# A change to a kernel

A Trainium2 kernel in raw Bass. Each change is traced through the code before it is run; then its result is given, and at the end why.

## The inputs

From the reference program:

~~~python
kernel_name = 'mk_cond_resid_d2_seqx_r2_36115d'
_drawn_inputs = setup_inputs
def setup_inputs(seed: int=0):
    np.random.seed(seed)
    _w = jnp.asarray
    def _rec_inputs():
        import jax
        import jax.numpy as jnp
        _rk = jax.random.key(seed)
        x = -7.109e-05 + 0.9999 * jax.random.normal(jax.random.fold_in(_rk, 1), (32, 128, 1024), jnp.float32)
        _lenS = 128 - jax.random.randint(jax.random.fold_in(_rk, 7), (32,), 0, max(1, 128 // 4) + 1, jnp.int32)
        _lenS2 = 128 - jax.random.randint(jax.random.fold_in(_rk, 8), (32,), 0, max(1, 128 // 4) + 1, jnp.int32)
        itok_B_1_198 = jax.random.randint(jax.random.fold_in(_rk, 11), (32,), 1, 199, jnp.int32)
        cond_1 = jax.random.uniform(jax.random.fold_in(_rk, 12), (32, 1), jnp.float32, 0.0, 1.37214)
        return (x, itok_B_1_198, cond_1)
    x, itok_B_1_198, cond_1 = _rec_inputs()
    def _L0_cond_setup():
        import jax, jax.numpy as jnp
        import numpy as np
        B, C, T = (128, 128, 1024)
        S, D = (200, 128)
        key = jax.random.key(seed)
        k1, k2, k3 = jax.random.split(key, 3)
        x = jax.random.normal(k1, (B, C, T), dtype=jnp.float32)
        conditions = jax.random.randint(k2, (B,), 0, S, dtype=jnp.int64)
        weights = jax.random.normal(k3, (S, C, D), dtype=jnp.float32) / jnp.sqrt(jnp.float32(C))
        return {'x': x, 'conditions': conditions, 'weights': weights}
    _L0_cond_all = _L0_cond_setup()
    _L0_cond_in = {k: v for k, v in _L0_cond_all.items() if k in ('weights',)}
    del _L0_cond_all
    def _L1_cond_setup():
        import jax, jax.numpy as jnp
        import numpy as np
        B, S, D_MODEL, NHEAD = (4, 1024, 1024, 16)
        HEAD_DIM = D_MODEL // NHEAD
        key = jax.random.key(seed)
        ks = jax.random.split(key, 6)
        scale = 1.0 / np.sqrt(D_MODEL)
        return {'hidden_states': jax.random.normal(ks[0], (B, S, D_MODEL), dtype=jnp.float32), 'attention_precision': jax.random.uniform(ks[1], (B, 1, 1), dtype=jnp.float32, minval=0.5, maxval=2.0), 'Wq': jax.random.normal(ks[2], (D_MODEL, D_MODEL), dtype=jnp.float32) * scale, 'Wk': jax.random.normal(ks[3], (D_MODEL, D_MODEL), dtype=jnp.float32) * scale, 'Wv': jax.random.normal(ks[4], (D_MODEL, D_MODEL), dtype=jnp.float32) * scale, 'Wo': jax.random.normal(ks[5], (D_MODEL, D_MODEL), dtype=jnp.float32) * scale}
    _L1_cond_all = _L1_cond_setup()
    _L1_cond_in = {k: v for k, v in _L1_cond_all.items() if k in ('Wq', 'Wk', 'Wv', 'Wo')}
    del _L1_cond_all
    return {'x': x, 'itok_B_1_198': itok_B_1_198, 'cond_1': cond_1, 'L0_cond_weights': _L0_cond_in['weights'], 'L1_cond_Wq': _L1_cond_in['Wq'], 'L1_cond_Wk': _L1_cond_in['Wk'], 'L1_cond_Wv': _L1_cond_in['Wv'], 'L1_cond_Wo': _L1_cond_in['Wo']}
def setup_inputs(seed=0):
    import zlib
    import numpy as np
    out = dict(_drawn_inputs(seed))
    spreads = {}
    factors = {}
    for name, (base, spread) in spreads.items():
        noise = np.random.default_rng([zlib.crc32(name.encode()), seed]).standard_normal(out[name].shape)
        drawn = base * np.exp(spread * noise) if base else spread * noise
        out[name] = jnp.asarray(drawn.astype(out[name].dtype))
    for name, factor in factors.items():
        out[name] = (out[name] * factor).astype(out[name].dtype)
    return out
~~~

## The kernel

This version passes the check below. Parts that the changes do not touch are left out, as marked.

~~~python
from contextlib import ExitStack
import numpy as np
import concourse.bass as bass
from concourse import mybir
B, S, D, H, HD = 32, 128, 1024, 16, 64
GB = 4
NG = B // GB
T = GB * S
DC = D // 128
NC = 4
NW = 200
NEG = -3.0e38
# ... lines 13 to 21 left out
NPAIR = (NG - 1) * GB // 2
T_OUT = T_PAIR + NPAIR * PAIR
# ... lines 24 to 30 left out
    def put(self, t, item):
        self.due.setdefault(round(t * TICK), []).append(item)
    def __call__(self, tick):
        return self.due.get(tick, ())
def cond_attention(nc, x, idx, cond, w0, wq, wk, wv, wo, mask_d, ident_d, out):
    f32, f32r, i32 = mybir.dt.float32, mybir.dt.float32r, mybir.dt.int32
    ACT, ALU, AX = mybir.ActivationFunctionType, mybir.AluOpType, mybir.AxisListType.X
    pe, act, dve, pool, sp = nc.tensor, nc.scalar, nc.vector, nc.gpsimd, nc.sync
# ... lines 39 to 48 left out
    with ExitStack() as ctx:
# ... lines 50 to 61 left out
        XH = [sb("XH0", [128, DC, T], f32r)]
        XL = [sb("XL0", [128, DC, T], f32r)]
        WSH, WSL = [None] * 7, [None] * 7
# ... lines 65 to 67 left out
        with ExitStack() as early:
            for n in range(3):
                slot(n, early)
            with nc.sbuf_tensor("t_W0a", [128, DC, 512], f32) as tile:
                W0 = [tile]
            slot(3, early)
        WH, WL, WX = [], [], []
# ... lines 75 to 79 left out
        with ExitStack() as early:
            slot(4, early)
            with nc.sbuf_tensor("t_W0b", [128, DC, 512], f32) as tile:
                W0.append(tile)
# ... lines 84 to 90 left out
        with nc.sbuf_tensor("t_VV0", [128, GB, 8, 128], f32r) as tile:
            VV = [tile]
        VH = [sb("VH0", [128, GB, 512], f32r)]
        with nc.sbuf_tensor("t_R1", [128, 2, D], f32) as tile:
            R1 = tile
        VL = [sb("VL0", [128, GB, 512], f32r)]
# ... lines 97 to 125 left out
        WEH = sb("WEH", [128, 4, 512], f32r)
# ... lines 127 to 130 left out
        WEL = sb("WEL", [128, 4, 512], f32r)
# ... lines 132 to 150 left out
        PJ = [pb(f"PJ{n}") for n in range(3)]
        SC = [pb("SC0"), pb("SC1")]
        PV2 = ctx.enter_context(nc.psum_tensor("p_PV", [128, 2, 512], f32))
# ... lines 154 to 178 left out
        dve_ix, dve_beta, pool_z = sem("index"), sem("beta"), sem("zeroed")
# ... lines 180 to 182 left out
        l_wv = [sem(f"load_wv_chunk{n}") for n in range(12)]
# ... lines 184 to 200 left out
        s_op = [sem(f"store_pair{n}") for n in range(2)]
        pool_S, act_A, dve_A = sem("pair_sum"), sem("pair_high"), sem("pair_low")
        pe_R, act_f, dve_c, pool_x = sem("product"), sem("first_product"), sem("gathered"), sem("x1_plus")
# ... lines 204 to 207 left out
        l0_load, l0_w, l0_wi, l0_wh, l0_wl, l0_xh, l0_xl, l0_a, l0_x1, l0_b, l0_X, l0_XL = (At() for _ in range(12))
        l0_back, l0_turn, x_high, x_low = (At() for _ in range(4))
        X_store, X_load, V_load, y_load, y_high, y_low = (At() for _ in range(6))
        order, bank_of, before = [], {}, {}
# ... lines 212 to 228 left out
        def plan_l0(bb, p):
            l0_wi.put(p - 2, bb)
# ... lines 231 to 243 left out
        def plan_l0_pair(bb, p):
            l0_load.put(p - (22 if bb == GB else 24), bb)
            l0_w.put(p - 32, bb)
            l0_wi.put(p - 13, bb)
            l0_wh.put(p - (9.75 if bb == GB else 6.25), bb)
            l0_wl.put(p - (9 if bb == GB else 5.5), bb)
            for h in range(2):
                q = p + 3 * h
                l0_xh.put(p + ((-12, -9.5) if bb == GB else (-9, -6.5))[h], (bb, h))
                l0_xl.put(p + ((-11, -8.5) if bb == GB else (-8, -5.5))[h], (bb, h))
                l0_a.put(q, (bb, h))
                l0_x1.put(q + 0.75, (bb, h))
                l0_b.put(q + 5, (bb, h))
                l0_X.put(q + (5.5, 5.75)[h], (bb, h))
                l0_XL.put(q + (7, 6.75)[h], (bb, h))
        def plan_l0_turned(bb, t, load, q, back, turn, high, low, xh_lead, wh_lead):
            l0_load.put(t + load, bb)
            l0_w.put(t + q - 32, bb)
            l0_wi.put(t + q - 10.5, bb)
            l0_wh.put(t + q - wh_lead, bb)
            l0_wl.put(t + q - wh_lead + 0.75, bb)
            l0_back.put(t + back, bb)
            for h in range(2):
                l0_xh.put(t + q - xh_lead + 2.5 * h, (bb, h))
                l0_xl.put(t + q - xh_lead + 1 + 2.5 * h, (bb, h))
                l0_a.put(t + q + 3 * h, (bb, h))
                l0_x1.put(t + q + 3 * h + 0.75, (bb, h))
# ... lines 271 to 277 stand in the diff
            l0_xh.put(-10 + h, (0, h))
            l0_xl.put(-9.5 + h, (0, h))
            l0_a.put(-5.5 + h, (0, h))
            l0_x1.put(-4 + h, (0, h))
            l0_b.put(-3 + h, (0, h))
            l0_X.put(-2 + 0.25 * h, (0, h))
            l0_XL.put(-1.5 + 0.25 * h, (0, h))
        for b in range(1, GB):
            plan_l0(b, 8 * b - 9)
        for p in range(2, NP):
            t = T_SEV + PAIR * (p - 2)
            for b in range(2):
                if turned_by_dve(2 * p + b):
                    plan_l0_turned(2 * p + b, t, *FIRST_TURNED.get(2 * p + b, TURNED[b]))
                else:
                    plan_l0_pair(2 * p + b, t - (30, 20)[b])
        T_load, T_add, T_high, T_low = At(), At(), At(), At()
        Z_add, S_high, S_low, r_at, g_at, P_at = (At() for _ in range(6))
        for c in range(4):
            T_load.put((10, 13, 30, 39)[c], c)
            for i in range(4):
                t = (24, 33, 42, 51)[c] + i
                T_add.put(t, (c, i))
                T_high.put(t + 1, (c, i))
                T_low.put(t + 2, (c, i))
        for p in range(2, NP):
            t = T_SEV + PAIR * (p - 2)
# ... lines 305 to 334 left out
        for j in range(NGRP):
            t0 = T_ATT + STEPS * j
            for c in range(NC):
                n = 4 * j + c
                for i, kind in enumerate("qk"):
                    block(kind, n)
                    for d in range(DC):
                        step_at.put(t0 + 16 * c + 8 * i + d, (kind, n, d))
                done = t0 + 16 * c + 8
                late = 2.5 if n else 0
                q_ev.put(done + late, n)
                ql_ev.put(done + late + 1, n)
                done += 8
                kh_ev.put(done + 0.25, n)
                kl_ev.put(done + 1, n)
                a = done + 5
                for u in range(GB):
                    k = u // 2
                    sc_at.put(a + k, GB * n + u)
                    mask_at.put(a + 1 + 2 * k, GB * n + u)
                    exp_at.put(a + (2, 3, 4, 5)[u], GB * n + u)
                move_at.put(a + 10, n)
                for k in range(2):
                    P = 2 * n + k
                    recip_at.put(a + 4 + 2 * k, P)
                    norm_at.put(a + 4.25 + 2 * k, P)
                    turn_at.put(a + 7.5 + 1.5 * k, P)
# ... lines 362 to 368 stand in the diff
                    other_at.put(v + 0.75, P)
                    own_at.put(own, P)
                    at_at.put(own + (3.25 if P == 2 * (4 * NGRP - 1) - 1 else 1.25), P)
            if j and j != NG:
                for i in range(8):
                    X_load.put(t0 - STEPS + ((25.5, 41.5)[i // 4] if j in (1, NG + 1) else (9.5, 25.5, 41.5)[i // 3]), (j, i))
            for k in range(2):
                V_load.put(t0 + ((-11, 2.75)[k] if j == 0 else -38.5 + 16 * k if j == NG else -6.5), (j, k))
            for u in range(GB):
                v_split.put(t0 + ((17, 19, 27.75, 28.75)[u] if j == 0 else 3.75 + u + 14 * (u // 2)), (j, u))
        t = T_ATT + STEPS * (NG - 1)
        for d, item in ((41.5, (2, 1)), (41.5, (2, 0)), (57.5, (3, 1)), (57.5, (2, 2)), (73.5, (3, 2)), (73.5, (3, 0))):
            W_load.put(t + d, item)
        W1_load = At()
        for n in range(2):
            W1_load.put(t + 9.5 + 16 * n, n)
        for b in range(GB):
            t = T_END + (-70.5, -54.5, -38.5, -22.5)[b]
            y_load.put(t, b)
            y_high.put(t + (11.75 if b == 0 else 10), b)
            y_low.put(t + 12.75, b)
        turns = [(b, half) for half in (1, 0) for b in range(GB)]
        x1_load = At()
        for o in range(N_OUT):
            x1_load.put(T_END + ((-4, -4, 8, 10)[o] if o < 4 else 30 + 4 * (o - 4)), o)
        SUM_PLACE = (0, 1, 3, 2)
# ... lines 395 to 418 left out
        for q in range(NPAIR):
# ... lines 420 to 460 left out
        XHP, XLP = ([t[:].rearrange("p d t -> p (d t)").rearrange("p (b d t) -> p b d t", b=2, d=DC) for t in ts] for ts in (XH, XL))
# ... lines 462 to 473 left out
        def wv_load(wi):
            return wi if wi < DC else DC + (wi - DC) // 2
        def wv_tile(wi):
            half, d = divmod(wi, DC)
            k, d = divmod(d, 4)
            high, low = ((WSH[(0, 2)[k]], WSL[(0, 2)[k]]) if half == 0 else (BH, BL) if k == 0 else (WSH[6], WSL[6]))
# ... lines 480 to 515 left out
        def v_operand(p, i):
            if i in (0, 2, 5):
                k, b = {0: (0, 0), 2: (1, 0), 5: (1, 1)}[i]
                return tuple(x_place(t, 2 * p + b, slice(4 * k, 4 * k + 4)) for t in (XHP, XLP))
# ... lines 520 to 524 left out
        def v_piece(n):
# ... lines 526 to 528 left out
            b, half = ((0, 0), (1, 1), (1, 0), (0, 1))[i]
            return 2 * (p + 2) + b, half
# ... lines 531 to 539 left out
        OPERAND = (0, 4, 1, 5, 3, 2, 6)
        def batches(q):
            b0 = GB * GROUP[NG + 1 + q // 2] + 2 * (q % 2)
            return b0, b0 + 1
# ... lines 544 to 591 left out
        def xp_loaded(q):
            return sum(16 if turned_by_dve(bb) else 64 for k in range(q % 2, q + 1, 2) for bb in batches(k))
        def x1_half(q, b, half):
            tile = R1[:, b, :] if q % 2 else xr[b][:]
            return tile[:, half * 512:(half + 1) * 512]
# ... lines 597 to 600 left out
        def wo_tile(k):
            tiles, half = {0: ((WH[0], WL[0]), 0), 1: ((VH[0], VL[0]), 0), 2: ((WH[0], WL[0]), 1), 3: ((WEH, WEL), 0),
                           4: ((WH[1], WL[1]), 0), 5: ((XH[0], XL[0]), 0), 6: ((WH[1], WL[1]), 1), 7: ((XH[0], XL[0]), 1)}[k]
            return tuple(t[:, 4 * half:4 * half + 4, :] for t in tiles)
# ... lines 605 to 615 left out
        def qk_piece(m):
            if m < 16:
                which, c, d = m // 2 % 2, m // 4, m % 2
                cols = slice(1024 * c + 512 * d, 1024 * c + 512 * d + 512)
                return tuple(t[which][:].rearrange("p d e -> p (d e)")[:, cols] for t in (WX, WH, WL))
# ... lines 621 to 638 left out
        def three(bank, lh, ll, rh, rl, first, last, goes_on=False):
            pe.matmul(bank, lh, rh, start=first, stop=False, skip_group_check=goes_on)
            pe.matmul(bank, lh, rl, start=False, stop=False, skip_group_check=goes_on)
            return pe.matmul(bank, ll, rh, start=False, stop=last, skip_group_check=goes_on)
        def pe_plain_v(n, d):
            half, b = divmod(n, GB)
            if d == 0:
                pe_wait_bank("v", n)
            if b == 0:
                pe.wait_ge(dve_w, 8 * half + d + 1)
            if half == 0 and d % 4 == 0:
                pe.wait_ge(dve_X, 2 * b + d // 4 + 1)
            wh_, wl_ = wv_tile(8 * half + d)
            mm = three(PJ[bank_of["v", n]][:], x_place(XHP, b, d), x_place(XLP, b, d), wh_, wl_, d == 0, d == DC - 1)
            if d == DC - 1:
                mm.then_inc(pe_v, 1)
        def pe_step(kind, item, d):
# ... lines 656 to 676 left out
            if item == 4 * NG:
                lh, ll = first_columns(XH, n)[:, d, :], first_columns(XL, n)[:, d, :]
            else:
                lh, ll = w_columns(WH[n])[:, c, d, :], w_columns(WL[n])[:, c, d, :]
            z = x_at_(j)
            mm = three(PJ[bank_of[kind, item]][:], lh, ll, x_chunk(XHP, z, d), x_chunk(XLP, z, d), d == 0, d == DC - 1)
            if d == DC - 1 and kind == "q":
                mm.then_inc(pe_q, 1)
            elif d == DC - 1:
                mm.then_inc(pe_k, 1)
# ... lines 687 to 705 left out
        def pe_v_step(p, i, d):
            if d == 0:
                pe_v_wait(p, i)
            lh, ll = v_operand(p, i)
            mm = three(v_bank(p, i)[:], lh[:, d], ll[:, d], WSH[i][:, d, :], WSL[i][:, d, :], i in (0, 1, 4) and d == 0, d == 3, i in (2, 3, 5, 6))
            if d == 3:
                mm.then_inc(pe_P, 1)
        def pe_scores(U):
            n, u = divmod(U, GB)
            cols = slice(u * 128, (u + 1) * 128)
# ... lines 716 to 721 left out
            three(SC[z][:, 256 * (u % 2):256 * (u % 2) + 256], QH[:, cols], QL[:, cols], KH[:, u, :], KL[:, u, :], True, True).then_inc(pe_sc, 1)
        def pe_values(U):
# ... lines 724 to 732 left out
            for h in range(2):
                moving = PS[:, 2 * u + h].rearrange("p a q -> p (a q)")
                mm = pe.matmul(PV2[:, z, 256 * h:256 * h + 256], VV[j % 2][:, u, 2 * c + h, :], moving, start=True, stop=True)
            mm.then_inc(pe_pv, 1)
        def pe_l0_a(bb, h):
            bank = l0_bank(bb, h)
            if bb < GB:
                if bb == 0 and h == 0:
                    pe.wait_ge(act_wh, 1)
                    pe.wait_ge(act_xh, 1)
                    pe.matmul(bank[:], wh[:], xh[0][:], start=True, stop=False)
                    pe.wait_ge(dve_xl, 1)
                    pe.matmul(bank[:], wh[:], xl[0][:], start=False, stop=False)
                    pe.wait_ge(l0_wl_done, 1)
                    pe.matmul(bank[:], wl[:], xh[0][:], start=False, stop=True).then_inc(pe_a, 1)
# ... lines 748 to 762 left out
            three(bank[:], wh[:], wl[:], xh[h][:], xl[h][:], True, True).then_inc(pe_a, 1)
        def pe_l0_b(bb, h):
            bank = l0_bank(bb, h)
# ... lines 766 to 768 left out
            for k in range(4):
                mm = pe.transpose(bank[:, k * 128:(k + 1) * 128], x1_half_of(bb, h)[:, k * 128:(k + 1) * 128], ident[:])
            mm.then_inc(pe_b, 1)
        def pe_out_step(tick):
# ... lines 773 to 777 left out
            half, o = 1 - g, GB * g + b
# ... lines 779 to 791 left out
            quarter = ((0, 2), (3, 1))[half][block_row]
            if b == 0 and quarter in RAW:
                pe.wait_ge(dve_O, wo_done(quarter, d))
            elif b == 0 and d == 0:
                pe.wait_ge(l_O[quarter], 32)
            row = (4 * block_row + 4 * half) % DC + d
            cols = slice(b * 128, (b + 1) * 128)
            rh, rl = wo_tile(quarter)
            first, last = block_row == 0 and d == 0, block_row == 1 and d == 3
            mm = three(plain_bank(o)[:], XH[1][:, row, cols], XL[1][:, row, cols], rh[:, d, :], rl[:, d, :], first, last, True)
            if last:
                mm.then_inc(pe_o, 1)
        def pe_product(q, i):
            bank = p_bank(q, i)
            lh, ll = operand(q, OPERAND[i])
            rh, rl = w_sum(i)
            pe.wait_ge(dve_A, 7 * q + OPERAND[i] + 1)
            if i in (2, 3, 5, 6):
                if i == 2:
                    pe.wait_ge(act_f, q + 1)
                else:
                    pe.wait_ge(dve_c, 6 * q + {3: 1, 5: 3, 6: 4}[i])
            elif q >= 2:
                pe.wait_ge(dve_c, 6 * (q - 2) + 6)
            elif q == 1:
                pe.wait_ge(dve_out, N_OUT)
            else:
                pe.wait_ge(dve_out, GB)
            if q == 0 and i in (1, 3, 4, 5):
                if i == 3:
# ... lines 822 to 836 stand in the diff
                for p, i, d in P_at(tick):
                    pe_v_step(p, i, d)
                pe_out_step(tick)
                for q, i in R_at(tick):
                    pe_product(q, i)
                for bb, h in l0_a(tick):
                    pe_l0_a(bb, h)
                    if bb == 0 and h == 1:
                        pe_zeros(1)
                for bb, h in l0_b(tick):
                    pe_l0_b(bb, h)
                    if bb == 0 and h == 1:
                        pe_zeros(4)
                for U in sc_at(tick):
                    pe_scores(U)
                for U in pv_at(tick):
                    pe_values(U)
        def act_x_halves(bb, h):
            act.wait_ge(l_x[x_slot(bb)], x_loaded(bb))
            if bb:
                act.wait_ge(pe_a, 2 * bb + h - 1)
            act.activation(as_half(bb, xh[h][:]), x_half(bb, h), ACT.Copy).then_inc(act_xh, 1)
        def act_X_half(bb, h):
            p, b = divmod(bb, 2)
            k = p - 2
            act.wait_ge(pe_b, products_turned(bb, h))
            if p in (2, 3):
# ... lines 864 to 868 left out
            act.activation(x_place(XHP, bb, slice(h * 4, h * 4 + 4)), four(l0_bank(bb, h)[:]), ACT.Copy).then_inc(act_X, 1)
# ... lines 870 to 878 left out
        def act_x_high(bb, h):
# ... lines 880 to 888 left out
            act.activation(x_place(XHP, bb, slice(h * 4, h * 4 + 4)), raw_x(p, b, h), ACT.Copy).then_inc(act_X, 1)
        def act_sum_high(p, i):
            k, s = p - 2, S_ORDER[i]
            act.wait_ge(pool_Z, 4 * k + s + 1)
            if k == 0:
                act.wait_ge(pe_v, 8)
            else:
                act.wait_ge(pe_P, 7 * (k - 1) + (1, 3, 4, 6)[i] + 1)
            act.activation(four(SH[:, s, :]), x_sum(s), ACT.Copy).then_inc(act_S, 1)
        def act_v_out(n):
            if n < 2 * GB:
                bank = PJ[bank_of["v", n]]
                act.wait_ge(pe_v, n + 1)
            else:
                k = (n - 2 * GB) // 4
                bank = v_bank(k + 2, 0)
                act.wait_ge(pe_P, 7 * k + 3)
            if n >= 4:
                act.wait_ge(s_V[n % 4], 16 * (n // 4))
            act.activation(v_slot(n), bank[:], ACT.Copy).then_inc(act_v, 1)
        def act_load_wo(k):
            act.wait_ge(pe_k, 62 if k == 4 else 64)
            act.dma_start(wo_half(k, 1).rearrange("p d e -> p (d e)"), wo_d[k]).then_inc(l_O[k], 16)
        def act_wo_high(k, d):
            if d == 0:
                act.wait_ge(l_O[k], 16)
                if k == 3:
                    act.wait_ge(pool_vl, GB * NGRP)
                else:
# ... lines 918 to 923 stand in the diff
                    if bb:
                        act.wait_ge(pe_a, 2 * bb)
                    act.activation(wh[:], wr[bb % 4][:], ACT.Copy).then_inc(act_wh, 1)
                for bb, h in l0_xh(tick):
                    act_x_halves(bb, h)
                for bb, h in l0_x1(tick):
                    act.wait_ge(pe_a, 2 * bb + h + 1)
                    if h == 0 and not turned_by_dve(bb):
                        if bb < GB:
                            act.wait_ge(dve_xl, 2 * bb + 2)
                        else:
                            act.wait_ge(pool_xl, 2 * (bb - GB) + 2)
                    act.activation(x1_half_of(bb, h), l0_bank(bb, h)[:], ACT.Copy).then_inc(act_x1, 1)
                for p in r_at(tick):
                    k = p - 2
                    act.wait_ge(pe_P, 7 * k + 1)
                    if k:
                        act.wait_ge(dve_g, 5 * k - 1)
                    else:
                        act.wait_ge(dve_TL, 16)
                    act.activation(GA[:, 0, :], v_bank(p, 0)[:], ACT.Copy).then_inc(act_r, 1)
                for bb, h in l0_X(tick):
                    act_X_half(bb, h)
                for bb, h in x_high(tick):
                    act_x_high(bb, h)
                for p, i in S_high(tick):
                    act_sum_high(p, i)
# ... lines 951 to 959 left out
                for wi in w_high(tick):
                    act.wait_ge(l_wv[wv_load(wi)], 16 if wi < DC else 32)
                    act.activation(wv_tile(wi)[0], W0[wi // 8][:, wi % 8, :], ACT.Copy).then_inc(act_w, 1)
# ... lines 963 to 975 left out
                for n in kh_ev(tick):
# ... lines 977 to 982 left out
                    for h in range(2):
                        r = slice(64 * h, 64 * h + 64)
# ... lines 985 to 1028 left out
                for q, i in A_high(tick):
# ... lines 1030 to 1033 left out
                    if q >= 2:
                        act.wait_ge(pe_R, 7 * (q - 1))
# ... lines 1036 to 1040 left out
                for q in f_at(tick):
                    act.wait_ge(pe_R, 7 * q + 1)
                    if q:
                        act.wait_ge(dve_c, 6 * (q - 1) + 3)
# ... lines 1045 to 1060 left out
        def dve_X_half(bb, h):
            p, b = divmod(bb, 2)
            k = p - 2
            chunks = slice(h * 4, h * 4 + 4)
            bank = four(l0_bank(bb, h)[:])
# ... lines 1066 to 1069 left out
            dve.tensor_tensor(x_place(XLP, bb, chunks), bank, x_place(XHP, bb, chunks).bitcast(f32), ALU.subtract).then_inc(dve_X, 1)
# ... lines 1071 to 1076 left out
            dve.tensor_copy(raw_x(p, b, 1), bank).then_inc(dve_XR, 1)
        def dve_gather(p, i):
            k = p - 2
            dve.wait_ge(pe_P, 7 * k + (2, 4, 5, 6, 7)[i])
            bank = v_bank(p, (1, 3, 4, 5, 6)[i])[:]
            if i == 0:
# ... lines 1083 to 1085 left out
                dve.tensor_tensor(GA[:, 1, :], bank, GA[:, 0, :], ALU.add).then_inc(dve_g, 1)
            elif i == 1:
                dve.tensor_tensor(GA[:, 2, :], bank, GA[:, 0, :], ALU.add).then_inc(dve_g, 1)
            else:
# ... lines 1090 to 1093 left out
                dve.tensor_tensor(v_slot(n), bank, GA[:, (2, 0, 1)[i - 2], :], ALU.add).then_inc(dve_g, 1)
        def dve_program():
            dve.wait_ge(l_ix, 16)
            dve.tensor_scalar(ix2[:], ix[:], 0, NW, ALU.is_lt, ALU.mult).then_inc(dve_ix, 1)
            dve.wait_ge(dve_ix, 1)
            dve.tensor_tensor(ix[:], ix[:], ix2[:], ALU.add).then_inc(dve_ix, 1)
            dve.wait_ge(dve_ix, 2)
            dve.tensor_scalar(ix2[:], ix[:], 0, NW - 1, ALU.max, ALU.min).then_inc(dve_ix, 1)
            for tick in range(T_START * TICK, (T_OUT + 4) * TICK):
# ... lines 1103 to 1110 left out
                if 0 in l0_wi(tick):
                    dve.wait_ge(l_w0[0], 16)
                    dve.wait_ge(l_ident, 16)
                    dve.tensor_tensor(wr[0][:], wr[0][:], ident[:], ALU.add).then_inc(l0_wi_done, 1)
# ... lines 1115 to 1127 left out
                for bb, h in x_low(tick):
                    p, b = divmod(bb, 2)
                    dve.wait_ge(act_X, 2 * bb + h + 1)
                    chunks = slice(h * 4, h * 4 + 4)
# ... lines 1132 to 1136 left out
                for wi in w_low(tick):
                    high, low = wv_tile(wi)
                    dve.wait_ge(act_w, wi + 1)
                    dve.tensor_tensor(low, W0[wi // 8][:, wi % 8, :], high.bitcast(f32), ALU.subtract).then_inc(dve_w, 1)
# ... lines 1141 to 1156 left out
                for n in kl_ev(tick):
                    pj = PJ[bank_of["k", n]][:].rearrange("p (b s) -> p b s", b=GB)
                    for h in range(2):
                        r, k = slice(64 * h, 64 * h + 64), slice(128 * h, 128 * h + 128)
# ... lines 1161 to 1165 left out
                for U in mask_at(tick):
# ... lines 1167 to 1174 left out
                    dve.scalar_tensor_tensor(
                        out=PP[:, u], in0=SC[u // 2][:, 256 * (u % 2):256 * (u % 2) + 256].rearrange("p (h k) -> p h k", h=2), scalar=beta[:, bb:bb + 1],
                        in1=mask[:].unsqueeze(1).to_broadcast([128, 2, 128]), op0=ALU.mult, op1=ALU.add).then_inc(dve_s, 1)
# ... lines 1178 to 1187 left out
                for P in own_at(tick):
# ... lines 1189 to 1194 left out
                    for h in range(2):
                        r = slice(64 * h, 64 * h + 64)
                        both = PV2[r, :, 256 * h:256 * h + 256].rearrange("p u (a q) -> p u q a", a=2)
                        dve.tensor_reduce(at_tile(P)[r], both, AX, ALU.add).then_inc(dve_M, 1)
                for c, k in O_split(tick - TICK):
                    dve.wait_ge(act_O, 3 * c + k + 1)
                    dve.tensor_tensor(OL[:], wo_rows(k), OH[:].bitcast(f32), ALU.subtract).then_inc(dve_O, 1)
                for k, d in O_low(tick):
                    if k == 5:
                        continue
                    dve.wait_ge(act_O, wo_rounded(k, d))
                    dve.tensor_tensor(wo_tile(k)[1][:, d], wo_half(k, 1)[:, d], wo_tile(k)[0][:, d].bitcast(f32), ALU.subtract).then_inc(dve_O, 1)
                for q, i in A_low(tick):
                    dve.wait_ge(act_A, 7 * q + i + 1)
                    ah, al = operand(q, i)
                    dve.tensor_tensor(al, raw_operand(q, i), ah.bitcast(f32), ALU.subtract).then_inc(dve_A, 1)
                for q, i in c_at(tick):
                    dve.wait_ge(pe_R, 7 * q + i + 2)
                    bank = p_bank(q, i + 1)[:]
                    if i == 0:
                        dve.wait_ge(act_f, q + 1)
                        if q:
                            dve.wait_ge(pool_x, 3 * q)
                        else:
                            dve.wait_ge(s_at[1], 16 * 64)
                        dve.tensor_tensor(LATE[:, 1, :], bank, LATE[:, 0, :], ALU.add).then_inc(dve_c, 1)
                    elif i == 2:
                        if q == 0:
                            dve.wait_ge(s_out[2], 32)
                        dve.tensor_tensor(LATE[:, 2, :], bank, LATE[:, 0, :], ALU.add).then_inc(dve_c, 1)
                    else:
                        b, half = {1: (0, 0), 3: (1, 1), 4: (1, 0), 5: (0, 1)}[i]
                        if i == 1:
# ... lines 1228 to 1234 stand in the diff
                    dve.tensor_tensor(out_tile(o), plain_bank(o)[:], out_tile(o), ALU.add).then_inc(dve_out, 1)
        def pool_x_sum(p, i):
            k = p - 2
            a11, a12, a21, a22 = raw_x(p, 0, 0), raw_x(p, 0, 1), raw_x(p, 1, 0), raw_x(p, 1, 1)
            if i == 0:
                wait_moved(pool, 2 * p + 1, 1)
                if k:
                    pool.wait_ge(dve_S, 4 * (k - 1) + 3)
                pool.tensor_tensor(x_sum(0), a21, a22, ALU.add).then_inc(pool_Z, 1)
            elif i == 1:
                pool.wait_ge(pool_Z, 4 * k + 1)
                pool.tensor_tensor(x_sum(1), x_sum(0), a11, ALU.subtract).then_inc(pool_Z, 1)
            elif i == 2:
                pool.wait_ge(pool_Z, 4 * k + 2)
                if turned_by_dve(2 * p + 1):
                    pool.wait_ge(dve_X, 4 * p + 3)
                pool.tensor_tensor(x_sum(2), a11, a21, ALU.subtract).then_inc(pool_Z, 1)
            else:
                if k:
                    pool.wait_ge(dve_S, 4 * (k - 1) + 4)
                else:
                    pool.wait_ge(dve_TL, 16)
                pool.tensor_tensor(x_sum(3), a12, x_sum(1), ALU.subtract).then_inc(pool_Z, 1)
        def pool_program():
            pool.memset(PRH[:].bitcast(f32), 0.0).then_inc(pool_z, 1)
            for tick in range(T_START * TICK, (T_OUT + 4) * TICK):
# ... lines 1261 to 1275 left out
                for bb in l0_wi(tick):
# ... lines 1277 to 1282 left out
                    pool.tensor_tensor(wr[bb % 4][:], wr[bb % 4][:], ident[:], ALU.add).then_inc(l0_wi_done, 1)
# ... lines 1284 to 1307 left out
                for P in at_at(tick):
                    pool.wait_ge(dve_M, 2 * P + 2)
                    pool.tensor_tensor(at_tile(P), at_tile(P), AC[:, P % 2], ALU.add).then_inc(pool_at, 1)
                for y in y_low(tick):
                    cols = slice(y * 128, (y + 1) * 128)
                    pool.wait_ge(act_Y, y + 1)
                    pool.tensor_tensor(XL[1][:, :, cols], y_piece(y), XH[1][:, :, cols].bitcast(f32), ALU.subtract).then_inc(pool_Y, 1)
# ... lines 1315 to 1327 left out
                for q, i in S_add(tick):
                    (a11, a21), (a12, a22) = ([y_half(q, k)[:, :, b, :] for b in range(2)] for k in range(2))
                    if i == 0:
# ... lines 1331 to 1336 left out
                        pool.tensor_tensor(sums(0), a21, a22, ALU.add).then_inc(pool_S, 1)
# ... lines 1338 to 1347 left out
                for q, i in x_at(tick):
                    b, half = ((1, 0), (0, 1), (1, 1))[i]
# ... lines 1350 to 1352 left out
                    else:
                        pool.wait_ge(dve_c, 6 * q + (1, 3)[i - 1])
                    pool.tensor_tensor(x1_half(q, b, half), x1_half(q, b, half), LATE[:, i, :], ALU.add).then_inc(pool_x, 1)
# ... lines 1356 to 1366 left out
        def sp_load_blocks(bb):
            sp.wait_ge(s_x1[x_slot(bb)], 16 * x_uses(bb))
            for j in range(4):
                src = x1_d[bb][:, 256 * j:256 * j + 256].rearrange("(i c) e -> c i e", c=32)
                to = x_tile(bb)[32 * j:32 * j + 32].rearrange("c (i e) -> c i e", i=4)
                sp.dma_start(to, src).then_inc(l_x[x_slot(bb)], 16)
        def sp_load_w0(bb):
            z = bb % 4
            if bb == 0:
                sp.wait_ge(dve_ix, 3)
# ... lines 1377 to 1380 left out
        def sp_load_wv(wi):
            half, d = divmod(wi, DC)
            sp.dma_start(W0[half][:, d, :], wv[d * 128:(d + 1) * 128, half * 512:(half + 1) * 512]).then_inc(l_wv[wv_load(wi)], 16)
        def sp_load_sums(c):
            if c >= 2:
                sp.wait_ge(dve_TL, 4 * (c - 1))
            for place in range(4):
                r0, c0 = 512 * (place // 2) + 128 * c, 512 * (place % 2)
                sp.dma_start(raw_wv(c)[place], wv[r0:r0 + 128, c0:c0 + 512]).then_inc(l_T[c % 2], 16)
# ... lines 1390 to 1397 left out
        def sp_store_v(n):
            bb, half = v_piece(n)
# ... lines 1400 to 1407 left out
            sp.dma_start(v_d[half][g][:, b * 512:(b + 1) * 512], v_slot(n)).then_inc(s_V[n % 4], 16)
# ... lines 1409 to 1416 left out
        def sp_store_qk(m):
            raw, high, low = qk_piece(m)
            which, k = divmod(m - 16, 8)
            cols = slice(512 * k, 512 * k + 512)
            sp.wait_ge(act_p, m + 1)
            sp.dma_start(wh_d[which][:, cols], high.bitcast(f32)).then_inc(s_p, 16)
            sp.wait_ge(dve_p, m + 1)
            sp.dma_start(wl_d[which][:, cols], low.bitcast(f32)).then_inc(s_p, 16)
        def qk_half(n, low, cells):
            return (wh_d, wl_d)[low][n - 2][:, 1024 * cells.start:1024 * cells.stop]
        def sp_load_W(n, part):
            cells = (slice(0, 1), slice(1, 2), slice(2, 4))[part]
            if n < 2:
                if part == 0:
                    sp.wait_ge(pe_P, 7 * (NP - 3) + 2 * n + 2)
                cols = slice(1024 * cells.start, 1024 * cells.stop)
                sp.dma_start(WX[n][:].rearrange("p d e -> p (d e)")[:, cols], (wq, wk)[n][0][:, cols]).then_inc(l_W[n][part], 16)
                return
            for low in range(2):
                if low == 0:
                    sp.wait_ge((pe_q, pe_k)[n - 2], 4 * NG - (3, 2, 0)[part])
                to = w_columns((WH, WL)[low][n % 2])[:, cells].bitcast(f32).rearrange("p c d e -> p (c d e)")
                sp.dma_start(to, qk_half(n, low, cells)).then_inc(l_W[n][part], 16)
        def sp_load_W1(n):
# ... lines 1441 to 1443 left out
            for low in range(2):
                to = first_columns((XH, XL)[low], n).bitcast(f32).rearrange("p d e -> p (d e)")
                sp.dma_start(to, qk_half(2 + n, low, slice(0, 1))).then_inc(l_W1, 16)
        def sp_load_X(j, i):
# ... lines 1448 to 1456 left out
            low, cols = i % 2, slice(1024 * (i // 2), 1024 * (i // 2) + 1024)
            to = (XH, XL)[low][z][:].bitcast(f32).rearrange("p d t -> p (d t)")[:, cols]
            sp.dma_start(to, (xth_d, xtl_d)[low][g][:, cols]).then_inc((l_XH, l_XL)[low][z], 16)
        def sp_load_V(j, k):
# ... lines 1461 to 1466 left out
            cols = slice(1024 * k, 1024 * k + 1024)
            sp.dma_start(VX[:, 2 * k:2 * k + 2, :].rearrange("p u e -> p (u e)"), v_d[j // NG][GROUP[j]][:, cols]).then_inc(l_V[k], 16)
        def sp_load_x1(o):
            b, half = turns[o]
# ... lines 1471 to 1478 left out
            sp.dma_start(out_tile(o), x1_d[GROUP[NG] * GB + b][:, half * 512:(half + 1) * 512]).then_inc(l_x1[o % 4], 16)
# ... lines 1480 to 1510 left out
        def sp_store_wo(c, k):
            cols = slice(c * 512, (c + 1) * 512)
            sp.wait_ge(act_O, 3 * c + k + 1)
            sp.dma_start(woh_d[k][:, cols], OH[:].bitcast(f32)).then_inc(s_O, 16)
            sp.wait_ge(dve_O, 3 * c + k + 1)
            sp.dma_start(wol_d[k][:, cols], OL[:].bitcast(f32)).then_inc(s_O, 16)
# ... lines 1517 to 1535 left out
        def sp_load_pair(q):
            g, b = divmod(batches(q)[0], GB)
# ... lines 1538 to 1540 left out
                sp.wait_ge(pe_o, GB)
            else:
                sp.wait_ge(dve_A, 7 * (q - 1))
            done = NG + 2 + q // 2
            sp_wait_at(done)
            src = at_d[g].rearrange("p (d t) -> p d t", d=DC)
            for k in range(2):
                to = y_half(q, k).rearrange("p d b s -> p d (b s)")
                sp.dma_start(to, src[:, 4 * k:4 * k + 4, b * 128:b * 128 + 256]).then_inc(l_yp[q % 2], 16)
        def sp_load_pair_x1(q):
            if q == 0:
                for n in range(4):
                    sp.wait_ge(s_out[n], 16 * 2)
            elif q == 1:
                sp.wait_ge(pe_o, GB)
            else:
                sp.wait_ge(s_op[q % 2], 64 * (q // 2))
            for k, bb in enumerate(batches(q)):
                tile = R1[:, k, :] if q % 2 else xr[k][:]
                if turned_by_dve(bb):
                    sp.dma_start(tile, x1_d[bb]).then_inc(l_xp[q % 2], 16)
                else:
                    for j in range(4):
                        src = x1_d[bb].rearrange("p (t j r) -> p j t r", t=DC, j=4)[:, j]
                        sp.dma_start(tile[:, 256 * j:256 * j + 256].rearrange("p (t r) -> p t r", t=DC), src).then_inc(l_xp[q % 2], 16)
        def sp_program():
            sp.dma_start(ix[:], idx).then_inc(l_ix, 16)
# ... lines 1568 to 1575 stand in the diff
                sp_load_wv(wi)
            sp_load_wv(8)
            sp_load_x(2)
            sp_load_wv(9)
            sp_load_w0(2)
            sp_load_wv(10)
            sp_load_wv(11)
            sp_load_x(3)
            sp_load_w0(3)
            for wi in range(12, 16):
                sp_load_wv(wi)
            for tick in range(T_START * TICK, (T_OUT + 4) * TICK):
                if tick == 0:
                    sp.dma_start(mask[:], mask_d).then_inc(l_const, 16)
                    sp.dma_start(beta[:], cond.to_broadcast([128, B])).then_inc(l_const, 16)
                for bb in l0_load(tick):
                    sp_load_x(bb)
                for bb in l0_w(tick):
                    sp_load_w0(bb)
                for c in T_load(tick):
                    sp_load_sums(c)
                for bb, h in l0_x1(tick):
                    if h == 1:
                        sp.wait_ge(act_x1, 2 * bb + 2)
                        sp.dma_start(x1_d[bb], x_tile(bb)).then_inc(s_x1[x_slot(bb)], 16)
                for bb in l0_back(tick):
                    sp_load_blocks(bb)
# ... lines 1603 to 1613 left out
                for j, i in X_load(tick):
                    sp_load_X(j, i)
                for j, k in V_load(tick):
                    sp_load_V(j, k)
                for n, part in W_load(tick):
                    sp_load_W(n, part)
                for n in move_at(tick):
                    sp_move_p(n)
                for P in at_at(tick):
                    n, k = divmod(P, 2)
                    j, c = divmod(n, NC)
                    t0 = (j // NG * NC + c) * T + 256 * k
                    sp.wait_ge(pool_at, P + 1)
                    sp.dma_start(at_d[GROUP[j]][:, t0:t0 + 256], at_tile(P).rearrange("p u s -> p (u s)")).then_inc(s_at[k], 16)
                for y in y_load(tick):
                    sp_load_y(y)
                for c, place in O_load(tick):
                    sp_load_wo_rows(c, place)
                for c, k in O_split(tick - TICK):
                    sp_store_wo(c, k)
                for c, k in O_add(tick - 6 * TICK):
                    sp_store_wo_sum(c, k)
                for k in O_copy(tick):
                    sp_copy_wo(k)
                for k in O_fetch(tick):
                    if k < 4:
# ... lines 1640 to 1647 stand in the diff
                    sp_load_pair_x1(q)
                for o in x1_load(tick):
                    sp_load_x1(o)
                for o in o_evict(tick):
                    b, half = turns[o]
                    sp.wait_ge(dve_out, o + 1)
                    sp.dma_start(out[GROUP[NG] * GB + b][:, half * 512:(half + 1) * 512], out_tile(o)).then_inc(s_out[o % 4], 16)
# ... lines 1655 to 1661 stand in the diff
        dve_program()
        act_program()
        pe_program()
_OUT = ((B, S, D), "float32")
def kernel(x, itok_B_1_198, cond_1, L0_cond_weights, L1_cond_Wq, L1_cond_Wk, L1_cond_Wv, L1_cond_Wo):
    import concourse.bacc as bacc
    from concourse.bass_utils import run_bass_kernel_spmd
    f = np.float32
    rows = np.arange(128)
    def by_blocks(w):
        return np.asarray(w).T.reshape(4, 8, 32, 1024).transpose(1, 0, 2, 3)
    def by_cells(w):
        return np.ascontiguousarray(by_blocks(w).reshape(8, 128, 2, 4, 128).transpose(2, 1, 3, 0, 4)).reshape(2, 128, 4096)
    arrays = {
        "x": np.ascontiguousarray(x),
        "idx": np.ascontiguousarray(itok_B_1_198).reshape(1, B),
        "cond": np.ascontiguousarray(cond_1).reshape(1, B),
        "w0": np.ascontiguousarray(L0_cond_weights),
        "wq": by_cells(L1_cond_Wq),
        "wk": by_cells(L1_cond_Wk),
        "wv": np.ascontiguousarray(by_blocks(L1_cond_Wv)).reshape(1024, 1024),
        "wo": np.ascontiguousarray(np.asarray(L1_cond_Wo).T),
        "mask": np.where(rows[None, :] <= rows[:, None], f(0), f(NEG)).astype(f),
        "ident": np.eye(128, dtype=f),
    }
    nc = bacc.Bacc("TRN2", target_bir_lowering=False, num_devices=1, dynamic_dma_scratch_size=1024)
# ... lines 1688 to 1692 left out
~~~

## The check

Each version is built for the chip and then run in the instruction-level simulator with its race detector on. The run must end, and the outputs must be finite and agree with the reference within bounds. A version can fail by a data race, a semaphore race, a deadlock, NaN or inf, wrong values, a read of memory that it has not written, or a refusal by the build. The simulator fills memory that was never written with NaN and refuses most reads of bytes that still belong to an earlier tile.

## Change 1, to the kernel above

~~~diff
--- before.py
+++ after.py
@@ -271,7 +271,7 @@
                 l0_turn.put(t + turn[h], (bb, h))
                 x_high.put(t + high[h], (bb, h))
                 x_low.put(t + low[h], (bb, h))
-        l0_wi.put(-8, 0)
+        l0_wi.put(-8.75, 0)
         l0_wh.put(-6.5, 0)
         l0_wl.put(-6.75, 0)
         for h in range(2):
@@ -362,7 +362,7 @@
                     last = n == 4 * NGRP - 1
                     half_at.put(a + (20 if last else 25.25) + 0.5 * k, P)
                     ptl_at.put(a + (20.75 if last else 26) + 1.5 * k, P)
-                    v = a + (27.25 + 3.25 * k if last else 29 + 4.5 * k)
+                    v = a + (26.5 + 4 * k if last else 29 + 4.5 * k)
                     own = v + (1.75 if n >= 4 * NGRP - 2 else (1.75, 8.5)[k])
                     for z in range(2):
                         pv_at.put(v, 2 * P + z)
@@ -822,15 +822,20 @@
                     pe.wait_ge(pool_O, 4)
                 else:
                     pe.wait_ge(dve_O, wo_done({1: 6, 4: 4, 5: 7}[i], 3))
-            for d in range(4):
+            final = q == NPAIR - 1 and i == 6
+            for d in range(3 if final else 4):
                 mm = three(bank[:], lh[:, d], ll[:, d], rh[:, d], rl[:, d], i in (0, 1, 4) and d == 0, d == 3, i in (2, 3, 5, 6))
-            mm.then_inc(pe_R, 1)
+            if not final:
+                mm.then_inc(pe_R, 1)
+                return
+            for cols in (slice(0, 256), slice(256, 512)):
+                three(bank[:, cols], lh[:, 3], ll[:, 3], rh[:, 3, cols], rl[:, 3, cols], False, True, True).then_inc(pe_R, 1)
         def pe_zeros(n):
             pe.wait_ge(pool_z, 1)
             for _ in range(n):
                 pe.matmul(PJ[2][:], PRH[:, 0:128], PRH[:, 0:512], start=True, stop=True)
         def pe_program():
-            pe_zeros(11)
+            pe_zeros(12)
             for tick in range(T_START * TICK, (T_OUT + 4) * TICK):
                 for kind, item, d in step_at(tick):
                     pe_step(kind, item, d)
@@ -918,6 +923,9 @@
                     act.wait_ge(pe_k, 62 if k == 4 else 64)
             act.activation(wo_tile(k)[0][:, d], wo_half(k, 1)[:, d], ACT.Copy).then_inc(act_O, 1)
         def act_program():
+            act.wait_ge(dve_ix, 3)
+            for d in range(4):
+                act.dma_start(W0[0][:, d, :], wv[d * 128:(d + 1) * 128, 0:512]).then_inc(l_wv[wv_load(d)], 16)
             for tick in range(T_START * TICK, (T_OUT + 4) * TICK):
                 for bb in l0_wh(tick):
                     act.wait_ge(l0_wi_done, bb + 1)
@@ -1228,7 +1236,13 @@
                             dve.wait_ge(l_xp[q % 2], xp_loaded(q))
                         else:
                             dve.wait_ge(pool_x, 3 * q + {3: 3, 4: 1, 5: 2}[i])
-                        dve.tensor_tensor(x1_half(q, b, half), bank, x1_half(q, b, half), ALU.add).then_inc(dve_c, 1)
+                        if q < NPAIR - 1 or i < 5:
+                            dve.tensor_tensor(x1_half(q, b, half), bank, x1_half(q, b, half), ALU.add).then_inc(dve_c, 1)
+                        else:
+                            for k in range(2):
+                                cols = slice(256 * k, 256 * k + 256)
+                                dve.wait_ge(pe_R, 7 * q + 7 + k)
+                                dve.tensor_tensor(x1_half(q, b, half)[:, cols], bank[:, cols], x1_half(q, b, half)[:, cols], ALU.add).then_inc(dve_c, 1)
                 for o in o_evict(tick):
                     dve.wait_ge(pe_o, o + 1)
                     dve.wait_ge(l_x1[o % 4], 16 * (o // 4 + 1))
@@ -1568,8 +1582,6 @@
             sp_load_x(0)
             sp.dma_start(ident[:], ident_d).then_inc(l_ident, 16)
             sp_load_w0(0)
-            for wi in range(4):
-                sp_load_wv(wi)
             sp_load_x(1)
             sp_load_w0(1)
             for wi in range(4, 8):
@@ -1640,8 +1652,12 @@
                         sp_load_wo(k)
                 for q, i in o_store(tick):
                     b, half = {1: (0, 0), 3: (1, 1), 4: (1, 0), 5: (0, 1)}[i]
-                    sp.wait_ge(dve_c, 6 * q + i + 1)
-                    sp.dma_start(out[batches(q)[b]][:, half * 512:(half + 1) * 512], x1_half(q, b, half)).then_inc(s_op[q % 2], 16)
+                    parts = 2 if q == NPAIR - 1 and i == 5 else 1
+                    for k in range(parts):
+                        n = 512 // parts
+                        sp.wait_ge(dve_c, 6 * q + i + 1 + k)
+                        to = out[batches(q)[b]][:, half * 512 + n * k:half * 512 + n * k + n]
+                        sp.dma_start(to, x1_half(q, b, half)[:, n * k:n * k + n]).then_inc(s_op[q % 2], 16)
                 for q in yp_load(tick):
                     sp_load_pair(q)
                 for q in xp_load(tick):
@@ -1655,7 +1671,7 @@
             for n in range(4):
                 sp.wait_ge(s_out[n], 16 * 2)
             sp.wait_ge(s_op[0], 64 * 7)
-            sp.wait_ge(s_op[1], 64 * 7)
+            sp.wait_ge(s_op[1], 64 * 7 + 16)
             sp_wait_at(NGRP)
         sp_program()
         pool_program()
~~~

### Trace

1. The hunks in order.
 - `l0_wi.put(-8.75, 0)`: the identity add into `wr[0]` on DVE is queued 0.75 earlier.
 - `v = a + (26.5 + 4 * k ...)`: for the last head chunk `pv_at` is 26.5 and 30.5 (was 27.25 and 30.5); `other_at`, `own_at` and `at_at` follow.
 - `pe_product`: for q = NPAIR-1 and i = 6, chunk d = 3 is split into column halves, each with its own `pe_R` increment.
 - `pe_zeros(12)`: one more zero matmul into `PJ[2]`.
 - `act_program`: four loads of `W0[0]` move from SP to the ACT queue behind `dve_ix >= 3`.
 - DVE `c_at`: for the last pair and i = 5 the add is split into two 256-column adds on the same PSUM bank.
 - The SP load loop for wi 0 to 3 is removed.
 - `o_store`: the last store is split in two.
 - The final `s_op[1]` wait becomes 64*7+16.

2. `l0_wi` at -8.75. DVE waits for `l_w0[0]` and `l_ident`. SP issues `sp_load_x(0)`, ident and `sp_load_w0(0)` ahead of the tick loop, and the last of these needs only `dve_ix >= 3`, which DVE raises before its own loop. The add now precedes the low half planned at -8.5, but nothing it waits for depends on that half. The reader, `l0_wh` at -6.5, still waits for `l0_wi_done`. `T_START` is left out, but `l0_xh.put(-10 + h, ...)` already plans work at an earlier tick. No cycle arises.

3. The earlier last value product. `half_at` is a+20 and a+20.5, and `ptl_at` is a+20.75 and a+22.25; all precede 26.5. The previous chunk has a smaller by 16, so its v values lie at a+13 and a+17.5 on this scale. Its k = 1 `own` is v+1.75 = a+19.25 (n >= 4*NGRP-2), ahead of a+26.5. The new own values are 28.25 and 32.25, so k = 0 is gathered before k = 1 is planned at 30.5. Per-engine P order is kept. The waits in `pe_values` are left out, but the hunk alters no count, so no new dependency appears in the printed lines.

4. `pe_zeros(12)`. `pe.wait_ge(pool_z, 1)` stands before it, and the `PRH` memset precedes that increment. All twelve write `PJ[2]` at the start of PE's program, before any tick's products. `start=True, stop=True` leaves no open group, and no count is attached.

5. The moved loads. Removed from SP: wi 0 to 3, each adding 16 to `l_wv[wi]`, with no wait inside `sp_load_wv`. Added on ACT: `wv_load(d)` = d for d < 8, destination `W0[0][:, d, :]`, source rows 128d to 128d+127, columns 0 to 511, which is half 0 exactly. ACT may issue DMAs. The reader `act.wait_ge(l_wv[wv_load(wi)], 16 if wi < DC else 32)` sees one increment per semaphore for the moved loads, so no two of them share one. Is there a deadlock through `act.wait_ge(dve_ix, 3)`? DVE needs only `l_ix >= 16` from SP's first DMA and its own three ops, none of which involves ACT. `slot(3, early)` can share the bytes of `t_W0a`, but its data comes much later, and the split of `W0` stays behind the same `act_w` and `dve_w` counts.

6. Counts of the split tail. NPAIR = 7*4/2 = 14, so the last pair is q = 13. Before i = 6, `pe_R` reaches 7*13+6 = 97; the halves make it 98 and 99. DVE at i = 5 first waits for 7*13+5+2 = 98, then `7*q + 7 + k`, which is 98 for k = 0 and 99 for k = 1. `dve_c` goes to 84 and 85. SP waits for 6*13+5+1+k = 84 and 85 and stores columns n*k to n*k+n with n = 256. `s_op[1]` gets seven pairs of four stores, 448, plus one more, 464 = 64*7+16. Earlier `s_op` waits concern q < 14 and fall before the extra increment. Counts agree.

7. Values of the split. `three(bank[:, cols], lh[:, 3], ll[:, 3], rh[:, 3, cols], rl[:, 3, cols], False, True, True)` accumulates with start False in all three matmuls, so no written bits are cleared; i = 6 had start False anyway. Chunks 0 to 2 cover the full 512 columns beforehand. Each half gets its own d = 3 terms once. `skip_group_check` is True for i = 6 throughout. The sums are right and the shapes [128, 256] match.

8. What else is live in that bank during the first add? `p_bank(q, 6)` is one 512-column fp32 bank, 2 KiB per partition: columns 0 to 255 and 256 to 511 are the same bank on the same 128 partitions. PE issues three matmuls for the low half; the third raises `pe_R` to 98. It then goes straight on to three for the high half, with no wait between: the loop holds only the `three(...)` call. DVE is released at 98 and runs `dve.tensor_tensor(x1_half(q, b, half)[:, cols], bank[:, cols], ...)` on the low columns. The only order towards the high-half matmuls is `pe_R >= 99`, which DVE awaits after issuing this read.

9. Does disjointness of columns close it? The Trainium skill's PSUM page says it does not: TensorE writing while VectorE reads one bank and one 32-partition quadrant is a collision even at disjoint columns, the hardware does not arbitrate, and the read mostly returns wrong data. Guarding must be by bank and quadrant. All four quadrants coincide here. Could DVE be late enough to miss it? When `pe_R` becomes 98, three 256-column matmuls remain, and DVE's other waits (`pool_x` at 3q+2) concern earlier work. Even when it is late, no semaphore orders the two.

10. Contrast with the old form: one increment after d = 3 meant DVE read the bank after PE's last write to it. The earlier reuses of these banks are ordered too: i = 2 waits for `act_f`, and i = 3, 5, 6 wait for `dve_c`. The new overlap is therefore introduced by the split alone.

11. Weighing. The moved loads, timing shifts and counts hold. The one fault is the DVE read of the low half of the last product bank against PE's unordered writes to the high half of that bank. It lies at the very end, with nothing found earlier. The forecast is a data race by PSUM bank conflict; the remaining doubt is whether the detector judges PSUM by bank or by bytes.

Verdict before the run: it fails with a data race (chance of passing: 33 in 100).

### Result

The version failed with a data race.

~~~text
PsumBankConflict: PSUM bank conflict (core 0): DVE READ(p_PJ2) and the earlier PE WRITE(p_PJ2) both use PSUM bank 2, partitions 0-31, and nothing orders them: the earlier instruction is PE instruction #7348 and engine DVE is only synchronized with PE instructions through #7345.
Prior Instruction I-20614 :  PE Matmult out=[dt.float32@p_PJ2_set+256:[[512, 128], [1, 256]]] in=[dt.float32r@t_WEH_set+1792:[[2048, 128], [1, 256]], dt.float32r@t_XL1_set+3456:[[4096, 128], [1, 128]]] start_tensor_calc=False stop_tensor_calc=True tile_size=(128, 128) tile_position=(0, 0)  update:S[product]++1
Current Instruction I-8270 : DVE TensorTensor wait:S[product]>=98 out=[dt.float32@t_R1_set+512:[[2048, 128], [1, 256]]] in=[dt.float32@p_PJ2_set:[[512, 128], [1, 256]], dt.float32@t_R1_set+512:[[2048, 128], [1, 256]]] op=AluOpType.add  update:S[gathered]++1
~~~

## Trying a fix

Step 8 found it: the DVE read of `p_PJ2` after `S[product]>=98` is ordered through PE #7345 only, while the high half's last write, at `+256`, is #7348, which raises `pe_R` to 99. The low add must wait for 99 too.

~~~diff
--- before.py
+++ after.py
@@ -1242,5 +1242,5 @@
                             for k in range(2):
                                 cols = slice(256 * k, 256 * k + 256)
-                                dve.wait_ge(pe_R, 7 * q + 7 + k)
+                                dve.wait_ge(pe_R, 7 * q + 8)
                                 dve.tensor_tensor(x1_half(q, b, half)[:, cols], bank[:, cols], x1_half(q, b, half)[:, cols], ALU.add).then_inc(dve_c, 1)
                 for o in o_evict(tick):
~~~

For q = 13 both adds now wait for 99, the increment of PE's last write to the bank, so every write precedes both reads. PE's final product waits for neither add, so no cycle arises. `dve_c` still reaches 84 and 85, and the split adds, split stores and the 464 count stay. The fault lay at the program's end, so little remains for it to have hidden; the chance is high. Chance of passing: 93 in 100.

The patched version passed the check.

The run confirms that holding the low add until 99 ends the conflict and that no later fault shows; the patched version was not run on a chip. It cures the fault. It gives up the overlap of the low add with PE's high-half matmuls, so no printed access to that bank starts on the count of 98 alone. The split adds and stores stay. No run tested the moved loads, `pe_zeros(12)` or the shifted ticks alone.

## Why change 1 failed

The rule comes from the Trainium skill's PSUM page: TensorE and VectorE must be kept apart by bank and 32-partition quadrant, disjoint columns included. Before the change one increment after the last full-width chunk released one whole-bank add, which kept them apart.

A chip would likely be harmed as well, though none was run: the page measured the collision error at disjoint columns and colliding readers mostly getting wrong data.

The trace in hindsight. The forecast of the trace was right. Step 8 decided it, and step 9 applied the rule. Recomputed: NPAIR 14; `pe_R` 97, 98, 99; `dve_c` 84 and 85; `s_op[1]` 448 + 16 = 464; own times a+28.25 and a+32.25. All agree. Step 3 leaned on the unprinted waits of `pe_values`, and step 5's "its data comes much later" on left-out lines that define and fill the slot. The result settles the last doubt: between two engines the detector judges PSUM by bank and 32-partition quadrant, not by bytes. The patched version leaves the moved loads, the shifted ticks, `pe_zeros(12)` and the split store as the change had them, and passes with them together.

To carry over. When a matmul group is split by columns so that VectorE or ScalarE can start on the first part, check whether the remaining matmuls write the same PSUM bank in any quadrant that the first part's reader uses; a count raised after the first part does not order the read against them.
